# A change to a kernel

A Trainium2 kernel in raw Bass. Each change is traced through the code before it is run; then its result is given, and at the end why.

## The inputs

From the reference program:

~~~python
kernel_name = 'mk_cond_resid_d2_seqx_r4_4d42ba'
~~~

The reference program's inputs, by name, type and shape:

~~~text
x: float32 [32, 256, 256]
cond_1024: float32 [32, 256]
L0_cond_base_up: float32 [256, 256]
L0_cond_base_down: float32 [256, 256]
L0_cond_ln_gamma: float32 [256]
L0_cond_ln_beta: float32 [256]
L0_cond_W1: float32 [256, 256]
L0_cond_bias1: float32 [256]
L0_cond_W2: float32 [256, 8192]
L0_cond_bias2: float32 [8192]
L1_cond_W: float32 [256, 512]
L1_cond_b: float32 [256]
L1_cond_alpha: float32 [256]
~~~

## The kernel

This version passes the check below. Parts that the changes do not touch are left out, as marked.

~~~python
from contextlib import ExitStack
import concourse.bass as bass
from concourse import mybir
F32 = mybir.dt.float32
BF16 = mybir.dt.bfloat16
F16 = mybir.dt.float16
ACT = mybir.ActivationFunctionType
ALU = mybir.AluOpType
AX = mybir.AxisListType
P = 128
EPS = 1e-5
VARIANCE = 6
def build(nc, x, cond, base_up, base_down, gamma, beta, W1, bias1, W2, bias2, W, b, alpha, out):
    B, T, D = x.shape
    C = D // P
    R = W2.shape[1] // (4 * D)
    TB = 512 // B
    NBLK = T // TB
    TOK = B * TB
    BG = P // R
    G = B // BG
    HALF = TOK // 2
    TILE_B = P // TB
    TILES = TOK // P
    assert C == 2 and G == 2 and TILES == 4 and NBLK % 2 == 0 and NBLK >= 6
    with ExitStack() as ctx:
        def sb(name, shape, dt=F32):
            return ctx.enter_context(nc.sbuf_tensor(name, shape, dt))
        def bank(name):
            return ctx.enter_context(nc.psum_tensor(name, [P, 512], F32))
        def sem(name):
            return ctx.enter_context(nc.semaphore(name))
        pre_gate = [[bank(f"pre_gate{p}{m}") for m in range(C)] for p in range(2)]
        mlp = [bank(f"mlp{m}") for m in range(C)]
        rank_ps = bank("rank_ps")
        turn = bank("turn")
        ident = sb("ident", [P, P])
        mask = sb("mask", [P, TILE_B, TB])
        w_nat = sb("w_nat", [P, C, 2 * D])
        wT = sb("wT", [P, 2 * C, D])
        wh_rest = sb("wh_rest", [P, C, D])
        wh_part = sb("wh_part", [P, 3, C, D], BF16)
        down = sb("down", [P, C, D])
        up_nat = sb("up_nat", [P, C, D])
        upT = sb("upT", [P, C, D])
        ones_bf = sb("ones_bf", [P, TOK], BF16)
        b_rows = sb("b_rows", [P, D])
        b_rest = sb("b_rest", [P, D])
        b_hi = sb("b_hi", [P, D], BF16)
# ... lines 50 to 59 stand in the diff
        cond_sq = sb("cond_sq", [B, D])
        cond_n = sb("cond_n", [B, D])
        stat = sb("stat", [B, 8])
        cols = sb("cols", [P, 4, C])
        leak_col = sb("leak_col", [P, C])
        condT = sb("condT", [P, C, B])
        cT = sb("cT", [P, C, B])
        hidT0 = sb("hidT0", [P, C, B])
        x_nat = sb("x_nat", [P, 2, TILES, D])
        xT = sb("xT", [P, 2, C, TOK])
        u_sb = sb("u_sb", [P, G, 2, P])
        v_sb = sb("v_sb", [P, G, 2, P])
        hid = sb("hid", [P, C, TOK])
        zp = sb("zp", [P, 2, C, TB, B, 2])
        h_all = sb("h_all", [P, 2, C, TB, B])
        yT = sb("yT", [P, 2, C, TOK])
        y_nat = sb("y_nat", [P, 2, TILES, D])
        gl = sb("gl", [P, C, B, 2])
        pre = sb("pre", [P, C, B, 2])
        h_hi = sb("h_hi", [P, C, B], F16)
# ... lines 80 to 91 stand in the diff
        y_stored = [sem(f"y_stored{p}") for p in range(2)]
        x_turned, x_copied = sem("x_turned"), sem("x_copied")
        y_turned, y_copied = sem("y_turned"), sem("y_copied")
        u_made, u_masked = sem("u_made"), sem("u_masked")
        v_made, v_masked = sem("v_made"), sem("v_masked")
        mid_made, hid_made = sem("mid_made"), sem("hid_made")
        mlp_made, z_made = sem("mlp_made"), sem("z_made")
        y_made = sem("y_made")
        gate_in, gate_out = sem("gate_in"), sem("gate_out")
        pre_made = sem("pre_made")
        hi_made, h_made, lo_made = sem("hi_made"), sem("h_made"), sem("lo_made")
        leaked = sem("leaked")
        def wait(eng, s, value):
            if not isinstance(value, int) or value > 0:
                eng.wait_ge(s, value)
# ... lines 107 to 115 left out
                body(n, n % 2, n // 2, n + 2 < NBLK, n + 1 < NBLK, True)
        block = ctx.enter_context(nc.Block())
        @block.sync
        def _(sp):
            def load_x(n, p):
                for q in range(TILES):
                    sp.dma_start(x_nat[:, p, q, :],
                                 x[q * TILE_B:(q + 1) * TILE_B, bass.ds(n * TB, TB), :]
                                 ).then_inc(x_landed[p], 16)
            def store_y(n, p, half):
# ... lines 126 to 147 stand in the diff
                    load_x(n + 3, 1 - p)
                if back:
                    for half in range(2):
                        wait(sp, y_copied, 4 * (n - 1) + 2 * half + 2)
                        store_y(n - 1, 1 - p, half)
            sp.wait_ge(x_turned, 2)
            load_x(2, 0)
            each_block(sp, body, peeled=4)
            for half in range(2):
                sp.wait_ge(y_copied, 4 * (NBLK - 1) + 2 * half + 2)
                store_y(NBLK - 1, (NBLK - 1) % 2, half)
            for p in range(2):
# ... lines 160 to 173 stand in the diff
                               base=0, pattern=[[-1, P]], channel_multiplier=1).then_inc(s_ident, 1)
            pool.memset(mask[:, :, :], 1.0).then_inc(s_mask, 1)
            pool.wait_ge(s_mask, 1)
            for rows in (slice(0, P // 2), slice(P // 2, P)):
                pool.affine_select(out=mask[rows], in_=mask[rows], compare_op=ALU.is_ge, fill=0.0,
                                   base=0, pattern=[[-R, TILE_B], [0, TB]], channel_multiplier=1).then_inc(s_mask, 1)
            pool.wait_ge(s_mask, 3)
# ... lines 181 to 186 stand in the diff
                if half == 0:
                    pe.wait_ge(x_landed[p], landed(n, p))
                    wait(pe, x_copied, 4 * n)
                    wait(pe, y_copied, 4 * (n - 3))
                else:
                    pe.wait_ge(x_copied, 4 * n + 2)
                for c in range(C):
                    for q in range(2):
                        mm = pe.transpose(turn[:, (2 * c + q) * P:(2 * c + q + 1) * P],
                                          x_nat[:, p, 2 * half + q, c * P:(c + 1) * P], ident[:, :])
                mm.then_inc(x_turned, 1)
            def turn_y(n, p, half):
                pe.wait_ge(y_made, 4 * n + 2 * half + 2)
                if half == 0:
                    pe.wait_ge(x_copied, 4 * min(n + 4, NBLK) if isinstance(n, int) else 4 * (n + 4))
                else:
                    pe.wait_ge(y_copied, 4 * n + 2)
                for q in range(2):
                    for c in range(C):
                        t0 = (2 * half + q) * P
                        mm = pe.transpose(turn[:, (2 * q + c) * P:(2 * q + c + 1) * P],
                                          yT[:, p, c, t0:t0 + P], ident[:, :])
                mm.then_inc(y_turned, 1)
# ... lines 210 to 218 stand in the diff
                    mm.then_inc(made, 1)
# ... lines 220 to 249 stand in the diff
                base(upT, hid[:, :, :], m, k, halves)
            def up_adapter(n, m):
                pe.wait_ge(v_masked, 4 * (n + 1))
                for g in range(G):
                    mm = pe.matmul(mlp[m][:, g * HALF:(g + 1) * HALF], a1T[:, g, m * P:(m + 1) * P],
                                   v_sb[:, g, :, :].rearrange("p j t -> p (j t)"), start=False, stop=(g == G - 1), skip_group_check=True)
                mm.then_inc(mlp_made, 1)
            def gate_bias(n, p, m):
# ... lines 258 to 292 stand in the diff
                    project_hid(n + 1, 0)
                if mid and s == 1:
                    project_hid(n + 1, 1)
                    up_base(n + 1, 0, 0, (0,))
                if mid and s == 2:
                    up_base(n + 1, 0, 0, (1,))
                    up_base(n + 1, 0, 1)
                if front and s == 3:
                    turn_x(n + 2, p, 1)
                if mid and s == 3:
                    up_base(n + 1, 1, 0)
                if mid and s == 4:
                    up_base(n + 1, 1, 1)
                    gate_bias(n + 1, q, 0)
                if mid and s == 5:
                    up_adapter(n + 1, 0)
                    gate_bias(n + 1, q, 1)
                if mid and s == 6:
                    up_adapter(n + 1, 1)
                if front and s == 7:
                    project_x(n + 2, p, 0)
                    project_x(n + 2, p, 1)
                if back and s == 8:
                    turn_y(n - 1, q, 0)
                if front and s == 8:
                    down_base(n + 2, p, 0, 0)
                if front and s == 9:
                    down_base(n + 2, p, 0, 1)
                if front and s == 10:
                    down_adapter(n + 2, 0)
                    down_base(n + 2, p, 1, 0, (0,))
                if back and s == 11:
                    turn_y(n - 1, q, 1)
                if front and s == 11:
                    down_base(n + 2, p, 1, 0, (1,))
                    down_base(n + 2, p, 1, 1, (0,))
                if front and s == 12:
                    down_base(n + 2, p, 1, 1, (1,))
                    down_adapter(n + 2, 1)
                if mid and s == 13:
                    gate_z(n + 1, q, 0, 0)
                    gate_z(n + 1, q, 1, 0, (0,))
                if mid and s == 14:
                    gate_z(n + 1, q, 1, 0, (1,))
                    gate_z(n + 1, q, 0, 1, (0,))
                if mid and s == 15:
                    gate_z(n + 1, q, 0, 1, (1,))
                    gate_z(n + 1, q, 1, 1)
            def step(n, p, s):
                if not (isinstance(n, int) and n == 0 and s == 0):
                    done = 2 * (TB * n + s) - 2
                    for k in range(C):
                        pe.wait_ge(hi_made, done + k + 1)
                        for m in range(C):
                            for w in range(3):
                                pe.matmul(pre_gate[p][m][:, s * B:(s + 1) * B],
                                          wh_part[:, w, k, m * P:(m + 1) * P], h_hi[:, k, :],
                                          start=False, stop=False, skip_group_check=True)
                    for k in range(C):
                        pe.wait_ge(lo_made, done + k + 1)
                        for m in range(C):
                            for w in range(2):
                                mm = pe.matmul(pre_gate[p][m][:, s * B:(s + 1) * B],
                                               wh_part[:, w, k, m * P:(m + 1) * P], h_lo[:, k, :],
                                               start=False, stop=(k == C - 1 and w == 1),
                                               skip_group_check=True)
                            if k == C - 1:
                                mm.then_inc(gate_in, 1)
            def turned(dst, src, n_in=P):
                pe.transpose(dst, src, ident[0:n_in, 0:n_in]).then_inc(s_prep_pe, 1)
# ... lines 363 to 431 stand in the diff
                    side_work(s, n, p, front, mid, back)
            each_block(nc.tensor, body)
            turn_y(NBLK - 1, (NBLK - 1) % 2, 0)
            turn_y(NBLK - 1, (NBLK - 1) % 2, 1)
        @block.scalar
        def _(act):
            def copy_x(n, p, half, c):
                if c == 0:
                    act.wait_ge(x_turned, 2 * n + half + 1)
                    wait(act, z_made, 4 * (n - 1))
                act.activation(xT[:, p, c, half * HALF:(half + 1) * HALF],
                               turn[:, c * HALF:(c + 1) * HALF], ACT.Copy).then_inc(x_copied, 1)
            def copy_y(n, p, half, q):
                if q == 0:
                    act.wait_ge(y_turned, 2 * n + half + 1)
                    if half == 0:
# ... lines 448 to 458 stand in the diff
                for c in range(C):
                    act.wait_ge(gate_in, t2 + c + 1)
                    act.activation(gl[:, c, :, 0], pre_gate[p][c][:, s * B:(s + 1) * B],
                                   ACT.Tanh, scale=0.5).then_inc(gate_out, 1)
                for c in range(C):
                    act.wait_ge(pre_made, t2 + c + 1)
                    act.activation(h_hi[:, c, :], pre[:, c, :, 1], ACT.Tanh).then_inc(hi_made, 1)
                    act.activation(h_all[:, p, c, s, :], pre[:, c, :, 1], ACT.Tanh).then_inc(h_made, 1)
            def side_work(s, n, p, front, mid, back):
                q = 1 - p
                if front and s in (1, 2):
                    copy_x(n + 2, p, 0, s - 1)
                if front and s in (4, 5):
                    copy_x(n + 2, p, 1, s - 4)
                if back and s in (9, 10):
                    copy_y(n - 1, q, 0, s - 9)
                if front and s in (11, 12):
                    gelu_piece(n + 2, 0, s - 11)
                if back and s in (12, 13):
# ... lines 478 to 497 stand in the diff
                    step(n, p, s)
                    side_work(s, n, p, front, mid, back)
            each_block(nc.scalar, body)
            for half in range(2):
                for q in range(2):
                    copy_y(NBLK - 1, (NBLK - 1) % 2, half, q)
        @block.vector
        def _(dve):
            def mask_piece(n, made, masked, dst, g, j):
                if g == 0 and j == 0:
                    dve.wait_ge(made, n + 1)
                rows = slice(j * P // 2, (j + 1) * P // 2)
                dve.tensor_tensor(dst[rows, g, j, :], rank_ps[rows, g * P:(g + 1) * P],
                                  mask[rows, :, :].rearrange("p b s -> p (b s)"), ALU.mult).then_inc(masked, 1)
            def y_piece(n, p, g, c):
                if g == 0 and c == 0:
                    dve.wait_ge(h_made, 2 * TB * (n + 1))
                    wait(dve, y_turned, 2 * (n - 1))
                bs = slice(g * BG, (g + 1) * BG)
                dve.scalar_tensor_tensor(
                    yT[:, p, c, g * HALF:(g + 1) * HALF].rearrange("p (b s) -> p b s", b=BG),
                    zp[:, p, c, :, bs, 1].rearrange("p s b -> p b s"), 2.0,
                    h_all[:, p, c, :, bs].rearrange("p s b -> p b s"), ALU.mult, ALU.add).then_inc(y_made, 1)
            def z_piece(n, p, m, g):
                if g == 0:
                    dve.wait_ge(mlp_made, 2 * n + m + 1)
                    if m == 0:
                        wait(dve, y_made, 4 * (n - 1))
                c0 = g * HALF
                dve.scalar_tensor_tensor(
                    zp[:, p, m, :, g * BG:(g + 1) * BG, 1].rearrange("p s b -> p b s"),
                    mlp[m][:, c0:c0 + HALF].rearrange("p (b s) -> p b s", b=BG), 0.5,
                    xT[:, p, m, c0:c0 + HALF].rearrange("p (b s) -> p b s", b=BG),
                    ALU.mult, ALU.add).then_inc(z_made, 1)
            def leak_h(c, state, p, s):
                dve.scalar_tensor_tensor(gl[:, c, :, 1], state, leak_col[:, c:c + 1],
                                         zp[:, p, c, s, :, 1], ALU.mult, ALU.add).then_inc(leaked, 1)
            def step(n, p, s, front, mid, back):
                t = TB * n + s
                for c in range(C):
                    dve.wait_ge(gate_out, 2 * t + c + 1)
                    dve.wait_ge(leaked, 2 * t + c + 1)
                    dve.tensor_tensor_scan(pre[:, c, :, :].rearrange("p b j -> p (b j)"),
                                           zp[:, p, c, s, :, :].rearrange("p b j -> p (b j)"),
                                           gl[:, c, :, :].rearrange("p b j -> p (b j)"),
                                           0.0, ALU.mult, ALU.add).then_inc(pre_made, 1)
                side_work(s, n, p, front, mid, back)
# ... lines 545 to 548 left out
                if not (isinstance(n, int) and t == T - 1):
                    if s == TB - 1:
                        dve.wait_ge(z_made, 4 * (n + 2))
                    for c in range(C):
                        leak_h(c, h_all[:, p, c, s, :], *((p, s + 1) if s < TB - 1 else (1 - p, 0)))
            def side_work(s, n, p, front, mid, back):
                q = 1 - p
                if back and s in (0, 1):
                    y_piece(n - 1, q, 0, s)
                if mid and s in (2, 3):
                    for j in range(2):
                        mask_piece(n + 1, v_made, v_masked, v_sb, s - 2, j)
                if back and s in (4, 5):
                    y_piece(n - 1, q, 1, s - 4)
                if mid and s in (6, 7):
                    z_piece(n + 1, q, 0, s - 6)
                if mid and s in (8, 9):
                    z_piece(n + 1, q, 1, s - 8)
            def late_side_work(s, n, p, front):
                if front and s in (8, 9):
                    for j in range(2):
                        mask_piece(n + 2, u_made, u_masked, u_sb, s - 8, j)
            chain = [0]
            def link(ins):
                chain[0] += 1
                ins.then_inc(s_dve, 1)
                dve.wait_ge(s_dve, chain[0])
            dve.memset(b_rows[:, :], 0.0).then_inc(s_zero, 1)
            dve.wait_ge(s_x0, 16)
            link(dve.tensor_reduce(stat[:, 0:1], cond_sb[:, :], AX.X, ALU.add))
            link(dve.tensor_scalar(stat[:, 1:2], stat[:, 0:1], 1.0 / D, None, ALU.mult))
            link(dve.tensor_scalar(cond_n[:, :], cond_sb[:, :], stat[:, 1:2], None, ALU.subtract))
            link(dve.tensor_tensor(cond_sq[:, :], cond_n[:, :], cond_n[:, :], ALU.mult))
            link(dve.tensor_reduce(stat[:, 5:6], cond_sq[:, :], AX.X, ALU.add))
            link(dve.tensor_scalar(stat[:, 2:3], stat[:, 5:6], 1.0 / D, EPS, ALU.mult, ALU.add))
            dve.wait_ge(s_act, 1)
            link(dve.reciprocal(stat[:, 4:5], stat[:, 3:4]))
# ... lines 586 to 607 stand in the diff
            link(dve.tensor_copy(wh_part[:, 1, :, :], wh_rest[:, :, :]))
            link(dve.tensor_tensor(wh_part[:, 2, :, :], wh_rest[:, :, :], wh_part[:, 1, :, :], ALU.subtract))
            link(dve.memset(b_part[:, :], 0.0))
            link(dve.tensor_copy(b_hi[:, :], b_rows[:, :]))
            link(dve.tensor_tensor(b_rest[:, :], b_rows[:, :], b_hi[:, :], ALU.subtract))
            link(dve.tensor_copy(b_mid[:, :], b_rest[:, :]))
# ... lines 614 to 651 stand in the diff
                    late_side_work(s, n, p, front)
            each_block(nc.vector, body)
            for g in range(G):
                for c in range(C):
                    y_piece(NBLK - 1, (NBLK - 1) % 2, g, c)
_INS = ["x", "cond_1024", "L0_cond_base_up", "L0_cond_base_down", "L0_cond_ln_gamma", "L0_cond_ln_beta",
        "L0_cond_W1", "L0_cond_bias1", "L0_cond_W2", "L0_cond_bias2", "L1_cond_W", "L1_cond_b",
        "L1_cond_alpha"]
def kernel(**inputs):
# ... lines 661 to 674 left out
~~~

## The check

Each version is built for the chip and then run in the instruction-level simulator with its race detector on. The run must end, and the outputs must be finite and agree with the reference within bounds. A version can fail by a data race, a semaphore race, a deadlock, NaN or inf, wrong values, a read of memory that it has not written, or a refusal by the build. The simulator fills memory that was never written with NaN and refuses most reads of bytes that still belong to an earlier tile.

## Change 1, to the kernel above

~~~diff
--- before.py
+++ after.py
@@ -50,10 +50,10 @@
         b_mid = sb("b_mid", [P, D], BF16)
         b_part = sb("b_part", [P, D], BF16)
         w1 = sb("w1", [P, C, D])
-        w2 = sb("w2", [P, C, 4, D * R])
-        bias2_sb = sb("bias2_sb", [P, D * R])
-        w_all = sb("w_all", [P, D * R])
-        adapt = sb("adapt", [P, 4, C, G, BG, R])
+        w2 = sb("w2", [P, 2, 2, C, 4, P * R // 2])
+        biasT = sb("biasT", [P, 4, C, R])
+        w_all = sb("w_all", [P, 2, P * R])
+        adapt = sb("adapt", [P, 4, C, B, R])
         a1T = sb("a1T", [P, G, D])
         b2T = sb("b2T", [P, G, D])
         cond_sb = sb("cond_sb", [B, D])
@@ -80,12 +80,15 @@
         h_lo = sb("h_lo", [P, C, B], F16)
         s_small, s_w, s_base, s_w1, s_bias2, s_x0 = (sem(n) for n in (
             "small_landed", "w_landed", "base_landed", "w1_landed", "bias2_landed", "cond_landed"))
-        s_w2 = [sem(f"w2_landed{j}") for j in range(4)]
+        s_w2 = [[sem(f"w2_landed{j}{k}") for k in range(C)] for j in range(4)]
         s_zero = sem("zeroed")
         s_ident, s_mask = sem("ident_ready"), sem("mask_ready")
         s_dve, s_act = sem("dve_chain"), sem("act_chain")
         s_prep_pe, s_prep_ev = sem("prep_matmul"), sem("prep_evacuated")
-        s_wgen, s_wev = sem("adapters_made"), sem("adapters_copied")
+        s_wgen, s_wcopy = sem("adapters_made"), sem("adapters_copied")
+        s_wturn, s_adapt = sem("adapters_turned"), sem("adapters_ready")
+        s_rows_ps, s_rows = sem("adapter_rows_turned"), sem("adapter_rows_ready")
+        s_pairs = sem("pairs_cleared")
         s_normed = sem("conditioning_normed")
         s_hid0 = sem("adapter_hidden_ready")
         x_landed = [sem(f"x_landed{p}") for p in range(2)]
@@ -126,22 +129,19 @@
                 for q in (2 * half, 2 * half + 1):
                     sp.dma_start(out[q * TILE_B:(q + 1) * TILE_B, bass.ds(n * TB, TB), :],
                                  y_nat[:, p, q, :]).then_inc(y_stored[p], 16)
+            def load_w2(stage, piece):
+                view = W2.rearrange("(k p) (t g j n) -> k t j p g n", p=P, t=2, g=4, j=2)
+                for k in range(C):
+                    sp.dma_start(w2[:, stage, piece, k, :, :], view[k, 1 - stage, piece]
+                                 ).then_inc(s_w2[2 * stage + piece][k], 16)
             sp.dma_start(cond_sb[:, :], cond).then_inc(s_x0, 16)
-            for i, v in enumerate((gamma, beta, bias1, alpha)):
-                sp.dma_start(cols[:, i, :], v.rearrange("(c p) -> p c", p=P),
-                             allow_slow_non_contiguous=True).then_inc(s_small, 16)
-            sp.wait_ge(s_zero, 1)
-            for i in range(3):
-                sp.dma_start(b_rows[32 * i:32 * i + 1, :], b.rearrange("(a d) -> a d", a=1)).then_inc(s_small, 16)
             sp.dma_start(w1[:, :, :], W1.rearrange("(c p) n -> p c n", p=P)).then_inc(s_w1, 16)
-            w2_v = W2.rearrange("(c p) (q n) -> p c q n", p=P, q=4)
-            for j in range(4):
-                for c in range(C):
-                    sp.dma_start(w2[:, c, :, j * 512:(j + 1) * 512],
-                                 w2_v[:, c, :, j * 512:(j + 1) * 512]).then_inc(s_w2[j], 16)
-                if j == 1:
-                    load_x(0, 0)
+            load_x(0, 0)
+            load_w2(0, 0)
+            load_w2(0, 1)
             load_x(1, 1)
+            load_w2(1, 0)
+            load_w2(1, 1)
             def body(n, p, i, front, mid, back):
                 if not isinstance(n, int) or n + 3 < NBLK:
                     sp.wait_ge(x_turned, 2 * (n + 2))
@@ -160,14 +160,9 @@
                 sp.wait_ge(y_stored[p], 16 * TILES * NBLK // 2)
         @block.gpsimd
         def _(pool):
-            for c in range(C):
-                pool.dma_start(w_nat[:, c, :], W[c * P:(c + 1) * P, :]).then_inc(s_w, 16)
+            pool.dma_start(w_nat[:, :, :], W.rearrange("(c p) n -> p c n", p=P)).then_inc(s_w, 16)
+            pool.dma_start(up_nat[:, :, :], base_up.rearrange("(c p) n -> p c n", p=P)).then_inc(s_base, 16)
             pool.dma_start(down[:, :, :], base_down.rearrange("(c p) n -> p c n", p=P)).then_inc(s_base, 16)
-            pool.dma_start(up_nat[:, :, :], base_up.rearrange("(c p) n -> p c n", p=P)).then_inc(s_base, 16)
-            bias2_v = bias2.rearrange("(q o n) -> q o n", q=4, o=1)
-            for q in range(4):
-                pool.dma_start(bias2_sb[q * B:(q + 1) * B, :],
-                               bias2_v[q].broadcast_to([B, D * R])).then_inc(s_bias2, 16)
             pool.memset(ident[:, :], 0.0).then_inc(s_ident, 1)
             pool.wait_ge(s_ident, 1)
             pool.affine_select(out=ident[:, :], in_=ident[:, :], compare_op=ALU.not_equal, fill=1.0,
@@ -181,6 +176,8 @@
             for rows in (slice(0, P // 2), slice(P // 2, P)):
                 pool.affine_select(out=mask[rows], in_=mask[rows], compare_op=ALU.is_ge, fill=0.0,
                                    base=R - 1, pattern=[[R, TILE_B], [0, TB]], channel_multiplier=-1).then_inc(s_mask, 1)
+            pool.wait_ge(s_mask, 5)
+            pool.memset(zp[:, :, :, :, :, 0].rearrange("p a c s b -> p (a c s b)"), 0.0).then_inc(s_pairs, 1)
         @block.tensor
         def _(pe):
             def turn_x(n, p, half):
@@ -210,9 +207,9 @@
             def project(q, src, g, made):
                 for k in range(C):
                     for j in range(2):
-                        t0 = (2 * g + j) * P
+                        t0, b0 = (2 * g + j) * P, (2 * g + j) * TILE_B
                         mm = pe.matmul(rank_ps[j * P // 2:(j + 1) * P // 2, g * P:(g + 1) * P],
-                                       adapt[:, q, k, g, j * TILE_B:(j + 1) * TILE_B, :]
+                                       adapt[:, q, k, b0:b0 + TILE_B, :]
                                        .rearrange("p b r -> p (b r)"),
                                        src[:, k, t0:t0 + P], start=(k == 0), stop=(k == C - 1))
                 if g == G - 1:
@@ -220,30 +217,31 @@
             def project_x(n, p, g):
                 if g == 0:
                     pe.wait_ge(x_copied, 4 * (n + 1))
-                    wait(pe, v_masked, 4 * n)
+                    if not (isinstance(n, int) and n == 1):
+                        wait(pe, v_masked, 4 * n)
                 project(2, xT[:, p, :, :], g, u_made)
             def project_hid(n, g):
                 if g == 0:
                     pe.wait_ge(u_masked, 4 * (n + 1))
                     pe.wait_ge(hid_made, 4 * (n + 1))
                 project(1, hid[:, :, :], g, v_made)
-            def base(weights, src, m, k, halves):
+            def base(weights, src, m, k, halves, banks=mlp):
                 if len(halves) == 2:
-                    pe.matmul(mlp[m][:, :], weights[:, k, m * P:(m + 1) * P], src[:, k, :],
+                    pe.matmul(banks[m][:, :], weights[:, k, m * P:(m + 1) * P], src[:, k, :],
                               start=(k == 0), stop=False, skip_group_check=True)
                 else:
                     c0 = halves[0] * HALF
-                    pe.matmul(mlp[m][:, c0:c0 + HALF], weights[:, k, m * P:(m + 1) * P],
+                    pe.matmul(banks[m][:, c0:c0 + HALF], weights[:, k, m * P:(m + 1) * P],
                               src[:, k, c0:c0 + HALF], start=(k == 0 and c0 == 0), stop=False,
                               skip_group_check=True)
-            def down_base(n, p, m, k, halves=(0, 1)):
-                if k == 0 and 0 in halves:
+            def down_base(n, p, m, k, halves=(0, 1), banks=mlp):
+                if k == 0 and 0 in halves and banks is mlp:
                     wait(pe, z_made, 4 * (n - 1) + 2 * (m + 1))
-                base(down, xT[:, p, :, :], m, k, halves)
-            def down_adapter(n, m):
+                base(down, xT[:, p, :, :], m, k, halves, banks)
+            def down_adapter(n, m, banks=mlp):
                 pe.wait_ge(u_masked, 4 * (n + 1))
                 for g in range(G):
-                    mm = pe.matmul(mlp[m][:, g * HALF:(g + 1) * HALF], b2T[:, g, m * P:(m + 1) * P],
+                    mm = pe.matmul(banks[m][:, g * HALF:(g + 1) * HALF], b2T[:, g, m * P:(m + 1) * P],
                                    u_sb[:, g, :, :].rearrange("p j t -> p (j t)"), start=False, stop=(g == G - 1), skip_group_check=True)
                 mm.then_inc(mid_made, 1)
             def up_base(n, m, k, halves=(0, 1)):
@@ -258,35 +256,17 @@
                 wait(pe, gate_out, 2 * TB * (n - 1))
                 pe.matmul(pre_gate[p][m][:, :], b_part[:, m * P:(m + 1) * P], ones_bf[:, :],
                           start=True, stop=False, skip_group_check=True)
-            def gate_z(n, p, m, k, halves=(0, 1)):
+            def gate_z(n, p, m, k, halves=(0, 1), stop=False):
                 pe.wait_ge(z_made, 4 * n + 2 * (k + 1))
                 s0, s1 = halves[0] * TB // 2, (halves[-1] + 1) * TB // 2
-                pe.matmul(pre_gate[p][m][:, s0 * B:s1 * B], wT[:, C + k, m * P:(m + 1) * P],
-                          zp[:, p, k, s0:s1, :, 1].rearrange("p s b -> p (s b)"),
-                          start=False, stop=False, skip_group_check=True)
-            def first_half(n, p):
-                turn_x(n, p, 0)
-                turn_x(n, p, 1)
-                for g in range(G):
-                    project_x(n, p, g)
-                for m in range(C):
-                    for k in range(C):
-                        down_base(n, p, m, k)
-                    down_adapter(n, m)
-            def second_half(n, p):
-                for g in range(G):
-                    project_hid(n, g)
-                for m in range(C):
-                    for k in range(C):
-                        up_base(n, m, k)
-                    up_adapter(n, m)
-                for m in range(C):
-                    gate_bias(n, p, m)
-                for k in range(C):
-                    for m in range(C):
-                        gate_z(n, p, m, k)
+                return pe.matmul(pre_gate[p][m][:, s0 * B:s1 * B], wT[:, C + k, m * P:(m + 1) * P],
+                                 zp[:, p, k, s0:s1, :, 1].rearrange("p s b -> p (s b)"),
+                                 start=False, stop=stop, skip_group_check=True)
             def side_work(s, n, p, front, mid, back):
                 q = 1 - p
+                if not back and s in (0, 1, 2, 3):
+                    pe.wait_ge(gate_out, 2 * s + s % 2 + 1)
+                    gate_z(0, 0, s % 2, s // 2, (1,))
                 if front and s == 0:
                     turn_x(n + 2, p, 0)
                 if mid and s == 0:
@@ -363,69 +343,104 @@
             pe.wait_ge(s_ident, 2)
             pe.wait_ge(s_normed, 1)
             for c in range(C):
-                turned(turn[:, c * B:(c + 1) * B], cond_sb[:, c * P:(c + 1) * P], B)
+                turned(rank_ps[:, c * B:(c + 1) * B], cond_sb[:, c * P:(c + 1) * P], B)
             for c in range(C):
-                turned(turn[:, (C + c) * B:(C + c + 1) * B], cond_n[:, c * P:(c + 1) * P], B)
+                turned(rank_ps[:, (C + c) * B:(C + c + 1) * B], cond_n[:, c * P:(c + 1) * P], B)
+            pe.wait_ge(s_w, 16)
+            for i in range(2 * C):
+                for j in range(C):
+                    c0 = ((i % 2) * C + j) * P
+                    mm = pe.transpose(pre_gate[1][i // 2][:, c0:c0 + P],
+                                      w_nat[:, j, i * P:(i + 1) * P], ident[:, :])
+                if i % 2:
+                    mm.then_inc(s_prep_pe, 1)
             pe.wait_ge(s_w1, 16)
             pe.wait_ge(s_prep_ev, 1)
             for m in range(C):
                 for k in range(C):
-                    mm = pe.matmul(mlp[0][:, m * B:(m + 1) * B], w1[:, k, m * P:(m + 1) * P], cT[:, k, :],
+                    mm = pe.matmul(mlp[1][:, m * B:(m + 1) * B], w1[:, k, m * P:(m + 1) * P], cT[:, k, :],
                                    start=(k == 0), stop=(k == C - 1))
             mm.then_inc(s_prep_pe, 1)
-            pe.wait_ge(s_w, 16 * C)
-            for i in range(2 * C):
-                bnk = (mlp[1], rank_ps)[i // 2]
-                for j in range(C):
-                    c0 = ((i % 2) * C + j) * P
-                    mm = pe.transpose(bnk[:, c0:c0 + P], w_nat[:, j, i * P:(i + 1) * P], ident[:, :])
-                if i % 2:
-                    mm.then_inc(s_prep_pe, 1)
+            turn_x(0, 0, 0)
             pe.wait_ge(s_base, 32)
-            pe.wait_ge(s_prep_ev, 1)
             for i in range(C):
                 for j in range(C):
-                    mm = pe.transpose(turn[:, (i * C + j) * P:(i * C + j + 1) * P],
+                    mm = pe.transpose(mlp[0][:, (i * C + j) * P:(i * C + j + 1) * P],
                                       up_nat[:, j, i * P:(i + 1) * P], ident[:, :])
             mm.then_inc(s_prep_pe, 1)
-            pe.wait_ge(s_hid0, 1)
-            pe.wait_ge(s_prep_ev, 3)
-            wbank = [mlp[0], mlp[1], rank_ps, pre_gate[0][0]]
-            for j in range(4):
-                pe.wait_ge(s_w2[j], 16 * C)
+            turn_x(0, 0, 1)
+            def make_adapters(stage, piece):
                 for k in range(C):
-                    for q in range(4):
-                        mm = pe.matmul(wbank[j][q * B:(q + 1) * B, :], hidT0[:, k, :],
-                                       w2[:, k, q, j * 512:(j + 1) * 512],
-                                       start=(k == 0), stop=(k == C - 1), tile_position=(0, q * B))
+                    pe.wait_ge(s_w2[2 * stage + piece][k], 16)
+                    for g in range(4):
+                        mm = pe.matmul(pre_gate[0][piece][g * B:(g + 1) * B, :], hidT0[:, k, :],
+                                       w2[:, stage, piece, k, g, :],
+                                       start=(k == 0), stop=(k == C - 1), tile_position=(0, g * B))
                 mm.then_inc(s_wgen, 1)
-            tb = [turn, pre_gate[0][1], pre_gate[1][0], pre_gate[1][1]]
-            pe.wait_ge(s_prep_ev, 4)
-            for c in range(C):
-                pe.wait_ge(s_wev, 2 * (c + 1))
-                wv = w_all[:, :].rearrange("p (d r) -> p d r", r=R)
+            def turn_adapters(stage, banks):
+                pe.wait_ge(s_wcopy, 2 * (stage + 1))
+                wv = w_all[:, stage, :].rearrange("p (d r) -> p d r", r=R)
                 for rh in range(2):
                     for r in range(4):
-                        mm = pe.transpose(tb[2 * c + rh][:, r * P:(r + 1) * P],
-                                          wv[:, c * P:(c + 1) * P, 4 * rh + r], ident[:, :])
-                    mm.then_inc(s_wgen, 1)
-            pe.wait_ge(s_wev, 4 + 16)
-            for i, (q, bnk) in enumerate(((0, mlp[0]), (3, mlp[1]))):
+                        mm = pe.transpose(banks[rh][:, r * P:(r + 1) * P], wv[:, :, 4 * rh + r], ident[:, :])
+                    mm.then_inc(s_wturn, 1)
+            def turn_rows(stage, q, bnk):
+                pe.wait_ge(s_adapt, 2 * (stage + 1))
                 for g in range(G):
                     for c in range(C):
                         c0 = (g * C + c) * P
                         mm = pe.transpose(bnk[:, c0:c0 + P],
-                                          adapt[:, q, c, g, :, :].rearrange("p b r -> p (b r)"), ident[:, :])
-                mm.then_inc(s_wgen, 1)
-            pe.wait_ge(s_wev, 4 + 16 + 2)
-            first_half(0, 0)
-            second_half(0, 0)
+                                          adapt[:, q, c, g * BG:(g + 1) * BG, :].rearrange("p b r -> p (b r)"),
+                                          ident[:, :])
+                mm.then_inc(s_rows_ps, 1)
+            pe.wait_ge(s_hid0, 1)
+            make_adapters(0, 0)
+            pe.wait_ge(s_prep_ev, 4)
+            pe.wait_ge(x_copied, 4)
             for m in range(C):
                 for k in range(C):
-                    mm = pe.matmul(pre_gate[0][m][:, 0:B], wT[:, k, m * P:(m + 1) * P], condT[:, k, :],
-                                   start=False, stop=(k == C - 1), skip_group_check=True)
-                mm.then_inc(gate_in, 1)
-            first_half(1, 1)
+                    down_base(0, 0, m, k)
+            turn_x(1, 1, 0)
+            make_adapters(0, 1)
+            turn_adapters(0, pre_gate[1])
+            turn_x(1, 1, 1)
+            turn_rows(0, 3, pre_gate[0][0])
+            for g in range(G):
+                project_x(0, 0, g)
+            pe.wait_ge(s_rows, 1)
+            for m in range(C):
+                down_adapter(0, m)
+            for g in range(G):
+                project_x(1, 1, g)
+            for m in range(C):
+                for k in range(C):
+                    down_base(1, 1, m, k, banks=pre_gate[1])
+                down_adapter(1, m, banks=pre_gate[1])
+            make_adapters(1, 0)
+            pe.wait_ge(hid_made, 4)
+            for m in range(C):
+                for k in range(C):
+                    up_base(0, m, k)
+            make_adapters(1, 1)
+            turn_adapters(1, (turn, rank_ps))
+            pe.wait_ge(s_adapt, 4)
+            for g in range(G):
+                project_hid(0, g)
+            turn_rows(1, 0, pre_gate[0][1])
+            pe.wait_ge(s_rows, 2)
+            for m in range(C):
+                up_adapter(0, m)
+            for m in range(C):
+                gate_bias(0, 0, m)
+            for m in range(C):
+                for k in range(C):
+                    pe.matmul(pre_gate[0][m][:, 0:B], wT[:, k, m * P:(m + 1) * P], condT[:, k, :],
+                              start=False, stop=False, skip_group_check=True)
+            for k in range(C):
+                for m in range(C):
+                    mm = gate_z(0, 0, m, k, (0,), stop=(k == C - 1))
+                    if k == C - 1:
+                        mm.then_inc(gate_in, 1)
             def body(n, p, i, front, mid, back):
                 for s in range(TB):
                     step(n, p, s)
@@ -448,11 +463,11 @@
                         wait(act, y_stored[p], 8 * TILES * (n - p))
                 act.activation(y_nat[:, p, 2 * half + q, :], turn[:, q * D:(q + 1) * D],
                                ACT.Copy).then_inc(y_copied, 1)
-            def gelu_piece(n, m, half):
+            def gelu_piece(n, m, half, banks=mlp):
                 if half == 0:
                     act.wait_ge(mid_made, 2 * n + m + 1)
                 c0 = half * HALF
-                act.activation(hid[:, m, c0:c0 + HALF], mlp[m][:, c0:c0 + HALF],
+                act.activation(hid[:, m, c0:c0 + HALF], banks[m][:, c0:c0 + HALF],
                                ACT.Gelu).then_inc(hid_made, 1)
             def step(n, p, s):
                 t2 = 2 * (TB * n + s)
@@ -478,20 +493,41 @@
                     copy_y(n - 1, q, 1, s - 12)
                 if front and s in (13, 14):
                     gelu_piece(n + 2, 1, s - 13)
+            for i, v in enumerate((gamma, beta, bias1, alpha)):
+                nc.scalar.dma_start(cols[:, i, :], v.rearrange("(c p) -> p c", p=P),
+                                    allow_slow_non_contiguous=True).then_inc(s_small, 16)
+            act.wait_ge(s_zero, 1)
+            for i in range(3):
+                nc.scalar.dma_start(b_rows[32 * i:32 * i + 1, :],
+                                    b.rearrange("(a d) -> a d", a=1)).then_inc(s_small, 16)
+            nc.scalar.dma_start(biasT[:, :, :, :], bias2.rearrange("(q c p r) -> p q c r", q=4, c=C, p=P)
+                                ).then_inc(s_bias2, 16)
             act.wait_ge(s_dve, VARIANCE)
             act.activation(stat[:, 3:4], stat[:, 2:3], ACT.Sqrt).then_inc(s_act, 1)
-            act.wait_ge(s_prep_pe, 5)
-            for m in range(C):
-                last = act.activation(hidT0[:, m, :], mlp[0][:, m * B:(m + 1) * B], ACT.Gelu,
+            act.wait_ge(s_prep_pe, 7)
+            act.wait_ge(s_small, 16 * 7)
+            for m in range(C):
+                last = act.activation(hidT0[:, m, :], mlp[1][:, m * B:(m + 1) * B], ACT.Gelu,
                                       bias=cols[:, 2, m:m + 1])
             last.then_inc(s_hid0, 1)
-            for n in range(2):
+            def copy_adapters(stage):
+                act.wait_ge(s_wgen, 2 * stage + 1)
+                act.activation(w_all[:, stage, 0:512], pre_gate[0][0][:, :], ACT.Copy).then_inc(s_wcopy, 1)
+            for half in range(2):
+                for c in range(C):
+                    copy_x(0, 0, half, c)
+            copy_adapters(0)
+            for half in range(2):
+                for c in range(C):
+                    copy_x(1, 1, half, c)
+            for m in range(C):
                 for half in range(2):
-                    for c in range(C):
-                        copy_x(n, n, half, c)
-                for m in range(C):
-                    for half in range(2):
-                        gelu_piece(n, m, half)
+                    gelu_piece(0, m, half)
+            copy_adapters(1)
+            act.wait_ge(v_made, 1)
+            for m in range(C):
+                for half in range(2):
+                    gelu_piece(1, m, half, pre_gate[1])
             def body(n, p, i, front, mid, back):
                 wait(act, y_made, 4 * (n - 1))
                 for s in range(TB):
@@ -586,22 +622,21 @@
             dve.tensor_scalar(cond_n[:, :], cond_n[:, :], stat[:, 4:5], None, ALU.mult).then_inc(s_normed, 1)
             dve.wait_ge(s_small, 16 * 7)
             dve.wait_ge(s_prep_pe, 4)
-            dve.tensor_copy(condT[:, :, :].rearrange("p c b -> p (c b)"), turn[:, 0:C * B])
+            dve.tensor_copy(condT[:, :, :].rearrange("p c b -> p (c b)"), rank_ps[:, 0:C * B])
             for c in range(C):
-                last = dve.tensor_scalar(cT[:, c, :], turn[:, (C + c) * B:(C + c + 1) * B],
+                last = dve.tensor_scalar(cT[:, c, :], rank_ps[:, (C + c) * B:(C + c + 1) * B],
                                          cols[:, 0, c:c + 1], cols[:, 1, c:c + 1], ALU.mult, ALU.add)
             last.then_inc(s_prep_ev, 1)
             link(dve.memset(ones_bf[:, :], 1.0))
             link(dve.memset(u_sb[:, :, :, :].rearrange("p g j t -> p (g j t)"), 0.0))
             link(dve.memset(v_sb[:, :, :, :].rearrange("p g j t -> p (g j t)"), 0.0))
-            link(dve.memset(zp[:, :, :, :, :, :].rearrange("p a c s b j -> p (a c s b j)"), 0.0))
             link(dve.tensor_scalar(leak_col[:, :], cols[:, 3, :], -1.0, 1.0, ALU.mult, ALU.add))
-            dve.wait_ge(s_prep_pe, 7)
-            dve.tensor_copy(wT[:, 0:C, :].rearrange("p c n -> p (c n)"), mlp[1][:, :]).then_inc(s_prep_ev, 1)
-            dve.tensor_scalar(wT[:, C:2 * C, :].rearrange("p c n -> p (c n)"), rank_ps[:, :], 2.0, None,
+            dve.wait_ge(s_prep_pe, 6)
+            dve.tensor_copy(wT[:, 0:C, :].rearrange("p c n -> p (c n)"), pre_gate[1][0][:, :]).then_inc(s_prep_ev, 1)
+            dve.tensor_scalar(wT[:, C:2 * C, :].rearrange("p c n -> p (c n)"), pre_gate[1][1][:, :], 2.0, None,
                               ALU.mult).then_inc(s_prep_ev, 1)
             dve.wait_ge(s_prep_pe, 8)
-            dve.tensor_copy(upT[:, :, :].rearrange("p c n -> p (c n)"), turn[:, :]).then_inc(s_prep_ev, 1)
+            dve.tensor_copy(upT[:, :, :].rearrange("p c n -> p (c n)"), mlp[0][:, :]).then_inc(s_prep_ev, 1)
             dve.wait_ge(s_prep_ev, 2)
             link(dve.tensor_copy(wh_part[:, 0, :, :], wT[:, 0:C, :]))
             link(dve.tensor_tensor(wh_rest[:, :, :], wT[:, 0:C, :], wh_part[:, 0, :, :], ALU.subtract))
@@ -614,38 +649,44 @@
             link(dve.tensor_copy(b_part[0:1, :], b_hi[0:1, :]))
             link(dve.tensor_copy(b_part[32:33, :], b_mid[32:33, :]))
             link(dve.tensor_tensor(b_part[64:65, :], b_rest[64:65, :], b_mid[64:65, :], ALU.subtract))
-            dve.wait_ge(s_bias2, 16 * 4)
-            wbank = [mlp[0], mlp[1], rank_ps, pre_gate[0][0]]
-            for j in range(4):
-                dve.wait_ge(s_wgen, j + 1)
-                dve.tensor_tensor(w_all[:, j * 512:(j + 1) * 512], wbank[j][:, :],
-                                  bias2_sb[:, j * 512:(j + 1) * 512], ALU.add).then_inc(s_wev, 1)
-            tb = [turn, pre_gate[0][1], pre_gate[1][0], pre_gate[1][1]]
-            for c in range(C):
+            def copy_adapters(stage):
+                dve.wait_ge(s_wgen, 2 * stage + 2)
+                dve.tensor_copy(w_all[:, stage, 512:1024], pre_gate[0][1][:, :]).then_inc(s_wcopy, 1)
+            def add_bias2(stage, banks):
+                q0 = 2 - 2 * stage
                 for rh in range(2):
-                    dve.wait_ge(s_wgen, 5 + 2 * c + rh)
-                    for q in range(4):
-                        src = tb[2 * c + rh][:, :].rearrange("p (r q g b) -> p q r g b", r=4, q=4, g=G)[:, q]
-                        dst = adapt[:, q, c, :, :, 4 * rh:4 * rh + 4].rearrange("p g b r -> p r g b")
-                        dve.tensor_copy(dst, src).then_inc(s_wev, 1)
-            for i, (dst, bnk) in enumerate(((a1T, mlp[0]), (b2T, mlp[1]))):
-                dve.wait_ge(s_wgen, 9 + i)
-                dve.tensor_copy(dst[:, :, :].rearrange("p g n -> p (g n)"), bnk[:, :]).then_inc(s_wev, 1)
+                    dve.wait_ge(s_wturn, 2 * stage + rh + 1)
+                    r0 = 4 * rh
+                    dve.tensor_tensor(
+                        adapt[:, q0:q0 + 2, :, :, r0:r0 + 4].rearrange("p q c b r -> p (q c) b r"),
+                        banks[rh][:, :].rearrange("p (r e b) -> p e b r", r=4, b=B),
+                        biasT[:, q0:q0 + 2, :, r0:r0 + 4].rearrange("p q c (o r) -> p (q c) o r", o=1)
+                        .broadcast_to([P, 2 * C, B, 4]), ALU.add).then_inc(s_adapt, 1)
+            def copy_rows(stage, dst, bnk):
+                dve.wait_ge(s_rows_ps, stage + 1)
+                dve.tensor_copy(dst[:, :, :].rearrange("p g n -> p (g n)"), bnk[:, :]).then_inc(s_rows, 1)
+            copy_adapters(0)
+            dve.wait_ge(s_bias2, 16)
+            add_bias2(0, pre_gate[1])
+            copy_rows(0, b2T, pre_gate[0][0])
             dve.wait_ge(s_mask, 5)
             for n in range(2):
                 for g in range(G):
                     for j in range(2):
                         mask_piece(n, u_made, u_masked, u_sb, g, j)
-                if n == 0:
-                    for g in range(G):
-                        for j in range(2):
-                            mask_piece(n, v_made, v_masked, v_sb, g, j)
-                    for m in range(C):
-                        for g in range(G):
-                            z_piece(n, n, m, g)
-                    dve.wait_ge(z_made, 4)
-                    for c in range(C):
-                        leak_h(c, condT[:, c, :], 0, 0)
+            copy_adapters(1)
+            add_bias2(1, (turn, rank_ps))
+            for g in range(G):
+                for j in range(2):
+                    mask_piece(0, v_made, v_masked, v_sb, g, j)
+            copy_rows(1, a1T, pre_gate[0][1])
+            for m in range(C):
+                for g in range(G):
+                    z_piece(0, 0, m, g)
+            dve.wait_ge(s_pairs, 1)
+            dve.wait_ge(z_made, 4)
+            for c in range(C):
+                leak_h(c, condT[:, c, :], 0, 0)
             def body(n, p, i, front, mid, back):
                 for s in range(TB):
                     step(n, p, s, front, mid, back)
~~~

### Trace

1. The hunks, in diff order.
- Allocations: `w2` becomes [P,2,2,C,4,512], `biasT` replaces `bias2_sb`, `w_all` is [P,2,1024], `adapt` is [P,4,C,B,R].
- Semaphores: `s_w2` per piece and k; new `s_wcopy`, `s_wturn`, `s_adapt`, `s_rows_ps`, `s_rows`, `s_pairs`.
- SP: `load_w2`; small loads leave for ACT.
- Pool: merged `w_nat` load, no bias2 load, memset of `zp[..., 0]`.
- PE helpers: `project` indices, `v_masked` skipped at n=1, `banks` argument, `gate_z` with `stop`, late halves of `gate_z(0)` in `side_work`.
- PE prologue: new order over all eight banks.
- ACT: `gelu_piece` banks, small DMAs, new prologue.
- DVE: rank_ps/pre_gate/mlp sources, no zp memset, `copy_adapters`, `add_bias2`, `copy_rows`.

2. Sizes. R=8 (`rh` in 2, `r` in 4), D=256, BG=16, B=32, TB=16, TOK=512, HALF=256, TILE_B=8. `w2` holds 16384 elements per partition before and after; `w_all` 2048 both times; `bias2_sb` (2048) shrinks to `biasT` (64). Space falls.

3. Are the W2 indices right? A column is q*2048+(c*128+p)*8+r. The view `(t g j n)` has strides 4096, 1024, 512, 1, so t picks q pairs, g=(q%2)*2+c, and j,n run over (p r). Stage 0 loads t=1, that is q=2,3, and `q0 = 2 - 2 * stage` is 2. Matmul rows are g*32+b. The transpose of `wv[:, :, 4*rh+r]` gives d on partitions and (e b) in 128 columns; `"p (r e b) -> p e b r"` matches dst `(q c) b r`, where q and c merge. `biasT` is read from `(q c p r)`, the same order. Three free dims each; in0 is PSUM, in1 SBUF, so only one PSUM input. `project` reads b0=(2g+j)*8, as the old g,j split did. These agree.

4. PE prep counts. `turned` gives s_prep_pe 1..4 in rank_ps; W transposes 5, 6 in pre_gate[1]; the w1 matmul 7 in mlp[1]; up transposes 8 in mlp[0]. DVE waits 4, 6, 8; ACT waits 7. s_prep_ev: cT 1, wT 2 and 3, upT 4. PE waits 1 before reading cT and 4 before reusing mlp[0] and pre_gate[1]. mlp[1] is read by ACT into `hidT0`, covered by `s_hid0`. Pool's merged load gives s_w=16, the value waited for.

5. Does moving the small DMAs to ACT stall? ACT waits `s_zero`, set by DVE's memset ahead of DVE's own waits here. Seven DMAs make s_small 112, and both ACT and DVE wait for it before using `cols`. The single bias DMA meets `dve.wait_ge(s_bias2, 16)`.

6. Stage 0 by hand. `turn_x(0,0,1)` wants x_copied 2; ACT passes s_prep_pe 7, set earlier on PE, and copies. `make_adapters(0,0)` fills pre_gate[0][0], s_wgen 1. PE waits x_copied 4 and starts down_base(0) in mlp. `turn_x(1,1,0)` sets x_turned 3. `make_adapters(0,1)` sets s_wgen 2. ACT and DVE each add one to s_wcopy; `turn_adapters(0)` waits 2, the sum of both. `turn_x(1,1,1)` wants x_copied 6, which ACT provides after x_turned 3. turn_rows(0) waits s_adapt 2 and overwrites pre_gate[0][0], whose ACT read was counted in s_wcopy.

7. Is rank_ps safe in project_x(1) without the v_masked wait? The reader is mask_piece(0) for u. `down_adapter(0, m)` before it waits u_masked 4. DVE's second mask overwrites `u_sb` only after u_made 2, incremented after down_adapter(0); the Trainium skill's TensorE page says MATMULs complete in program order. Closed.

8. down_base(1) in pre_gate[1]: the DVE bias reads ended at s_adapt 2, waited for by turn_rows(0). down_adapter(1) waits u_masked 8; mid_made becomes 4. make_adapters(1,0) rewrites pre_gate[0][0] after copy_rows(0), by `s_rows` 1.

9. Stage 1. up_base(0) overwrites mlp after hid_made 4, all four gelus of block 0. ACT then copies at s_wgen 3, DVE at 4; ACT's stage 1 increment cannot come early, since s_wgen 3 follows PE's s_wcopy 2 wait. `turn` was last read at x_copied 8, waited for by project_x(1); rank_ps at u_masked 8. s_wturn 3, 4; s_adapt 4; v_made 1; s_rows_ps 2; v_masked 4; s_rows 2. DVE's order (mask v, then copy_rows) matches PE. No cycle appears.

10. Could gelu(1) spoil `hid`? It waits v_made 1, after up_base(0) and project_hid(0) on PE. Could `gate_bias(1, 1, m)` overwrite pre_gate[1] while ACT reads it? Its own wait is `2 * TB * 0`, hence none. But `project_hid(1, 0)` at s=0 waits hid_made 8, the last gelu of block 1, before s=4. Closed there. up_base(1) at s=1 overwrites mlp, which z_piece(0) reads; the prologue's gate_z waits z_made 4 first.

11. The split gate. gate_bias(0) starts all 512 columns of each bank after s_rows 2 and s_wcopy 4, so the bits are set. condT and the first half of gate_z add without start, and the k=1 matmuls raise gate_in to 1 and 2, one per bank. The late halves: s=0 waits gate_out 1, writes m=0,k=0; s=1 waits 4, m=1,k=0; s=2 waits 5, m=0,k=1; s=3 waits 8, m=1,k=1. Each wait is exactly ACT's read of the same bank in that step. ACT's next read needs gate_in from step s+1, later on PE. Columns 256..511 are first read at step 8; the last late write is at s=3. A middle step such as s=9 sees all terms. The definition of `back` for each block stands in left-out lines; turn_y(n-1) under `back` implies it is false for block 0, and `body(..., True)` is printed for the later form.

12. The zp memset. Pool writes `zp[..., 0]` with nothing ordering it against DVE's z_piece writes or PE's gate_z reads in the prologue. Do they share bytes? Those use `[..., 1]`, alternate 4-byte words. Would a coarse overlap test object? In the version that passes, ACT writes `gl[:, c, :, 0]` for step s while leak_h may write `gl[:, c, :, 1]`, unordered and interleaved in the same way. The scan, reading both, comes after `dve.wait_ge(s_pairs, 1)`. The merged pattern steps 2 over 2048 elements, with strides a 2048, c 1024, s 64 consistent. Column 1 is read only after z_made.

13. DVE's own chains. The removed zp link shifts later chain numbers, but `link` counts itself and VARIANCE=6 comes before it. leak_h reads zp after z_made 4 and leak_col after its link. `b_part`, `ones_bf`, `wh_part` precede copy_adapters on DVE, and PE waits s_rows 2 before the first gate_bias. Later, turn_x(2) overwrites `turn` after s_adapt 4; copy_x(2) waits z_made 4; down_base(2) waits 6.

14. Weighing. No wait lacks its increment, no bank is reused before its reader is counted, and the layouts agree. The riskiest new access is the write of gate_bias(1) to pre_gate[1] after ACT's gelu(1), closed by `pe.wait_ge(hid_made, 4 * (n + 1))` in project_hid; next is the late gate_z half, closed by `pe.wait_ge(gate_out, 2 * s + s % 2 + 1)`. Some risk remains in the left-out block driver. The forecast is that the version passes.

Verdict before the run: it passes the check (chance of passing: 88 in 100).

### Result

The version passed the check.

## Why change 1 passed

A near version failed with a data race:

~~~text
PsumBankConflict: PSUM bank conflict (core 0): Activation READ(pre_gate00) and the earlier PE WRITE(pre_gate00) both use PSUM bank 0, partitions 0-31, and nothing orders them: the earlier instruction is PE instruction #151 and engine Activation is only synchronized with PE instructions through #149.
Prior Instruction I-471 :  PE Matmult wait:S[z_made]>=2 out=[dt.float32@pre_gate00_set+256:[[512, 128], [1, 256]]] in=[dt.float32@zp_set+513:[[4096, 128], [2, 256]], dt.float32@wT_set+512:[[1024, 128], [1, 128]]] start_tensor_calc=False stop_tensor_calc=False tile_size=(128, 128) tile_position=(0, 0) 
[cut]
~~~

From that version to this one:

~~~diff
--- before.py
+++ after.py
@@ -266,4 +266,5 @@
                 q = 1 - p
                 if not back and s in (0, 1, 2, 3):
+                    pe.wait_ge(gate_out, 2 * s + s % 2 + 1)
                     gate_z(0, 0, s % 2, s // 2, (1,))
                 if front and s == 0:
~~~

The easiest place to break is the half of block 0's `gate_z` moved into `side_work`. PE writes columns 256 to 511 of a `pre_gate[0]` bank while ACT's step s reads 32 columns of it, `s * B:(s + 1) * B`. Disjoint columns do not help: the Trainium skill's PSUM page says two engines on one bank and quadrant collide whatever the address.

`gate_in` orders ACT's read after the step's matmuls only, and the late matmul follows them on PE. `pe.wait_ge(gate_out, 2 * s + s % 2 + 1)` supplies the other direction. It waits for 1, 4, 5, 8 at s = 0 to 3, which are exactly ACT's reads of banks m = 0, 1, 0, 1 in those steps. ACT's next read of the bank needs `gate_in` from step s+1, issued later on PE.

The near version lacks only that line. Its message names a PE write at `pre_gate00_set+256` with `zp_set+513` (8*32*2+1) and `wT_set+512`: this is `gate_z(0, 0, 0, 0, (1,))` at s = 0. The ACT read is likely the step 0 Tanh of `pre_gate[0][0]`; its instruction is not printed. The wait `z_made>=2` orders PE behind DVE, not behind ACT.

The trace in hindsight. The forecast was right. Step 11 decided it: it matched 1, 4, 5 and 8 to ACT's read of the same bank, and tied the next read to the next `gate_in`. Step 14 ranked `gate_bias(1)` into `pre_gate[1]` first and this wait second; the near run failed at the second, while a fault at the first was not run. Step 11's `back` false for block 0 rests on the left-out driver, inferred from the `True` call and `turn_y(n - 1, q, 0)`. The pass settles for the simulator the doubt in step 12 about interleaved `zp` words. It proves nothing further about the chip.

To carry over. When matmuls are moved from a prologue into a loop where another engine already reads the same PSUM bank, check for a wait on that reader's latest read of the bank, even if the columns differ. Count its value for each trip, and check that the reader's next read is ordered after the moved write.
